# A change to a kernel

A Trainium2 kernel in raw Bass. Each change is traced through the code before it is run; then its result is given, and at the end why.

## The inputs

From the reference program:

~~~python
kernel_name = 'mk_lm_tower_d1_tok_ids256_r4_841f17'
~~~

The reference program's inputs, by name, type and shape:

~~~text
x: int32 [32, 128]
itok_BS_0_255: int32 [32, 128]
itok_BS_0_511: int32 [32, 128]
itok_BS_0_127: int32 [32, 128]
itok_BS_0_63: int32 [32, 128]
itok_BS_0_3: int32 [32, 128]
L0_tok_E_et: float32 [64, 16]
L0_tok_E_fc: float32 [64, 16]
L0_tok_E_sc: float32 [128, 16]
L0_tok_E_of: float32 [128, 16]
L0_tok_E_tt: float32 [64, 16]
L0_tok_E_rc: float32 [4, 16]
L0_tok_W: float32 [64, 96]
L0_tok_b: float32 [64]
L0_tok_gamma: float32 [64]
L0_tok_beta: float32 [64]
L0_attn_Q: float32 [8, 64, 64]
L0_attn_E: float32 [8, 64, 64]
L0_ffn_gamma: float32 [64]
L0_ffn_beta: float32 [64]
L0_ffn_Wr: float32 [64, 8]
L0_ffn_br: float32 [8]
L0_ffn_W1: float32 [8, 64, 128]
L0_ffn_b1: float32 [8, 128]
L0_ffn_W2: float32 [8, 128, 64]
L0_ffn_b2: float32 [8, 64]
~~~

## The kernel

This version passes the check below. Parts that the changes do not touch are left out, as marked.

~~~python
from contextlib import ExitStack
import concourse.bass as bass
from concourse import mybir
P = 128
ALU = mybir.AluOpType
ACT = mybir.ActivationFunctionType
AX = mybir.AxisListType
F32 = mybir.dt.float32
F16 = mybir.dt.float16
BF16 = mybir.dt.bfloat16
I32 = mybir.dt.int32
RMAX = bass.bass_isa.ReduceOp.max
class Steps:
    def __init__(self, eng, sem, base=0, per_iteration=None):
        self.eng, self.sem, self.base, self.n, self.per = eng, sem, base, 0, per_iteration
    def done(self, instruction):
        instruction.then_inc(self.sem, 1)
        self.n += 1
    def settle(self):
        self.eng.wait_ge(self.sem, self.base + self.n)
    def close(self):
        assert self.per is None or self.n == self.per, (self.n, self.per)
def lm_tower(nc, idx, tables, W, b, gamma, beta, Q, E, fgamma, fbeta, Wr, br, W1, b1, W2, b2, out):
    B, S = idx[0].shape
    N = B * S
    NT = N // P
    TG = 4
    NG = NT // TG
    GC = TG * P
    TR = 2 * TG
    D, KW = W.shape
    EMB = KW // len(tables)
    H = Q.shape[0]
    NX, _, FH = W1.shape
    HP = H // 2
    NC = 4
    EPS = 1e-5
    LIFT = (16.0, 1024.0, 1024.0)
# ... lines 39 to 41 left out
    with ExitStack() as ctx:
        def sb(name, shape, dt=F32):
            return ctx.enter_context(nc.sbuf_tensor(name, shape, dt))
        def sem(name):
            return ctx.enter_context(nc.semaphore(name))
        bank = [ctx.enter_context(nc.psum_tensor(f"bank{i}", [P, 512], F32)) for i in range(8)]
# ... lines 48 to 51 left out
        causal_q = sb("causal_q", [P, P])
        ones = sb("ones", [P, P])
        sel = sb("sel", [96, NC * P], BF16)
        row_i = sb("row_i", [P, NC], I32)
# ... lines 56 to 143 left out
        both = sb("both", [P, TR, NX])
# ... lines 145 to 177 left out
        q_done = sem("q_done"); qh_ready = sem("qh_ready"); q_used = sem("q_used")
# ... lines 179 to 191 left out
        N_WGT = 16 * 11
        ROUTE = 19
        OM_BANK = [0, 1, 2, 0, 1, 2, 0, 1]
        def q_bank(g, n):
            return bank[(3, 4, 7, 5)[n]] if isinstance(g, int) and g == 0 else bank[4]
        def a_bank(g, t):
            return bank[0] if isinstance(g, int) and g >= NG - 2 and t == 2 else bank[3]
        def tiles(g):
            return bass.ds(g * TG, TG)
        def wait(eng, s, value):
            if not isinstance(value, int) or value > 0:
                eng.wait_ge(s, value)
        @block.sync
        def _(sp):
            sp.wait_ge(emb_zero, 1)
            for n, (t, (c, r)) in enumerate(zip(tables, place)):
                v = t.shape[0]
                sp.dma_start(emb[r:r + v, c, n * EMB:(n + 1) * EMB], t).then_inc(s_emb, 16)
            for n, a in enumerate(idx):
                sp.dma_start(idx_i[n:n + 1, :], a.rearrange("(a b) s -> a (b s)", a=1)).then_inc(s_idx, 16)
            sp.dma_start(q_raw[0:D, :, :], Q.rearrange("h i j -> i h j")).then_inc(s_q, 16)
            sp.dma_start(q_raw[D:P, :, :], Q.rearrange("h i j -> i h j")).then_inc(s_q, 16)
            sp.dma_start(gam[:, :], gamma.rearrange("(a n) -> a n", a=1).broadcast_to([P, D])).then_inc(s_gam, 16)
            sp.dma_start(bet[:, :], beta.rearrange("(a n) -> a n", a=1).broadcast_to([P, D])).then_inc(s_gam, 16)
            sp.dma_start(e_raw[:, :, :], E.rearrange("h i j -> i h j")).then_inc(s_wgt, 16)
            for a in range(2):
                sp.dma_start(w1_raw[a * D:a * D + D, :, :], W1.rearrange("e d f -> d e f")).then_inc(s_wgt, 16)
                sp.dma_start(wr_raw[a * D:a * D + D, :], Wr).then_inc(s_wgt, 16)
                sp.dma_start(fg[a * D:a * D + D, :], fgamma.rearrange("(d a) -> d a", a=1)).then_inc(s_wgt, 16)
            sp.dma_start(fb[0:D, :], fbeta.rearrange("(d a) -> d a", a=1)).then_inc(s_wgt, 16)
            sp.dma_start(b1_raw[:, :], b1).then_inc(s_wgt, 16)
            sp.dma_start(br_raw[:, :], br.rearrange("(a n) -> a n", a=1)).then_inc(s_wgt, 16)
            sp.dma_start(w2[:, :, :], W2.rearrange("e f d -> f e d")).then_inc(s_wgt, 16)
            sp.wait_ge(b2_zero, 1)
            for k in (0, 8, 32, 40, 64, 72):
                sp.dma_start(b2_raw[k:k + NX, :], b2).then_inc(s_b2, 16)
            out_v = out.rearrange("(g t) p d -> p g t d", t=TG)
            res_v = res[:, :, :].rearrange("p (g t) d -> p g t d", t=TG)
            with sp.Fori(0, NG) as g:
                sp.wait_ge(res_ready, g + 1)
                sp.dma_start(out_v[:, bass.ds(g, 1), :, :].rearrange("p g t d -> p (g t) d"),
                             res_v[:, bass.ds(g, 1), :, :].rearrange("p g t d -> p (g t) d")).then_inc(s_out, 16)
            sp.wait_ge(s_out, 16 * NG)
        @block.gpsimd
        def _(pool):
            st = Steps(pool, pool_step)
            def link(ins):
                st.done(ins)
                st.settle()
            def select(a, pattern, base, slope, compare=ALU.not_equal, fill=1.0):
                link(pool.affine_select(out=a, in_=a, compare_op=compare, fill=fill, base=base, pattern=pattern,
                                        channel_multiplier=slope))
            pool.memset(emb[:, :, :], 0.0).then_inc(emb_zero, 1)
            link(pool.memset(ones[:, :], 1.0))
            pool.sem_inc(s_ones, 1)
            link(pool.memset(ident[:, :], 0.0))
# ... lines 248 to 264 left out
            def convert(k):
                x = slice(2 * k * GC, 2 * (k + 1) * GC)
                pool.tensor_copy(idx_b[0:6, x], idx_i[:, x]).then_inc(idx_more, 1)
# ... lines 268 to 282 left out
            def over(a, g):
                return a[:, g * TG:(g + 1) * TG].unsqueeze(2).broadcast_to([P, TG, D])
# ... lines 285 to 299 left out
                def f(k):
                    return hstats[:, g * TG:(g + 1) * TG, k]
# ... lines 302 to 319 left out
            def normal(g):
                pool.wait_ge(rstd_ready, g - 1)
                wait(pool, s_ready, g)
                pool.wait_ge(s32_ready, g)
                pool.tensor_tensor(sn[:, :, :], h[:, g * TG:(g + 1) * TG, :], over(mean, g), ALU.subtract).then_inc(sn_step, 1)
                pool.wait_ge(sn_step, g - 1)
                pool.tensor_tensor(sn[:, :, :], sn[:, :, :], over(rstd, g), ALU.mult).then_inc(sn_ready, 1)
            def keep(g, u):
                pool.wait_ge(sn_ready, g - 1)
                pool.wait_ge(a_done, (g - 1) * TG)
                pool.tensor_copy(s32[:, u, :, :], sn[:, :, :]).then_inc(s32_ready, 1)
# ... lines 331 to 350 left out
                def f(k):
                    return stats[:, x:y, k]
                def step(ins):
                    lc.done(ins)
                    lc.settle()
# ... lines 356 to 390 left out
        def _(dve):
            st = Steps(dve, dve_setup)
            def link(ins):
                st.done(ins)
                st.settle()
            def row(a):
                return a.rearrange("p a d -> p (a d)")
# ... lines 398 to 423 left out
            def one_hot(g, u):
                for c in range(NC):
                    if c == 0:
                        dve.wait_ge(spread, g * NC + 1)
                        src = bank[0][:, :]
                    else:
                        dve.wait_ge(copied, g * 3 + c)
                        src = idx_c[:, u, c, :]
                    dve.tensor_scalar(hot[:, u, c, :], src, row_id[:, c:c + 1], None, ALU.is_equal).then_inc(hot_ready, 1)
            def z_moments(g):
                dve.wait_ge(z_read, g + 2)
                for t in range(TG):
                    tt = bass.ds(g * TG + t, 1)
                    dve.bn_stats(row(stats[:, tt, :]), row(z[:, tt, :])).then_inc(z_stats, 1)
            def scales(x, y):
                link(dve.tensor_scalar(peak_all[:, x:y], peak_all[:, x:y], 1e-30, None, ALU.max))
                link(dve.tensor_scalar(pow2[:, x:y].bitcast(I32), peak_all[:, x:y].bitcast(I32), 0x7F800000, None,
                                       ALU.bitwise_and))
                link(dve.reciprocal(up[:, x:y], pow2[:, x:y]))
                for k in range(x, y):
                    dve.tensor_scalar(up[:, k:k + 1], up[:, k:k + 1], LIFT[k], None, ALU.mult).then_inc(scale_ready, 1)
                    st.done(dve.tensor_scalar(down[:, k:k + 1], pow2[:, k:k + 1], 1.0 / LIFT[k], None, ALU.mult))
                st.settle()
# ... lines 447 to 459 left out
                def f(k):
                    return stats[:, a:b, k]
# ... lines 462 to 472 left out
            def over(a, x, y):
                return a[:, x:y].unsqueeze(2).broadcast_to([P, y - x, D])
            def add_eps(x, y):
                dve.tensor_scalar(tmp[:, x:y], var[:, x:y], EPS, None, ALU.add).then_inc(batch_var, 1)
            def embed_scalars(x, y, root, n):
                dve.wait_ge(batch_sd, root)
                dve.reciprocal(rstd1[:, x:y], tmp2[:, x:y]).then_inc(ln1_ready, 1)
                dve.wait_ge(ln1_ready, n)
            def h_moments(g):
                wait(dve, h_ready, g)
                for t in range(TG):
                    tt = bass.ds(g * TG + t, 1)
                    dve.bn_stats(row(hstats[:, tt, :]), row(h[:, tt, :])).then_inc(h_stats, 1)
            def first_normal(g):
                x, y = g * TG, (g + 1) * TG
                ch.done(dve.tensor_tensor(s32[:, g, :, :], h[:, x:y, :], over(mean, x, y), ALU.subtract))
                ch.settle()
                dve.tensor_tensor(s32[:, g, :, :], s32[:, g, :, :], over(rstd, x, y), ALU.mult).then_inc(s32_ready, 1)
                dve.wait_ge(s32_ready, g + 1)
                twice = s32[:, g, :, :].unsqueeze(2).broadcast_to([P, TG, 2, D])
                wait(dve, t_done, g)
                ch.done(dve.tensor_copy(s16[:, :, 0:2, :], twice))
                ch.settle()
                dve.tensor_tensor(s16[:, :, 2:4, :], twice, s16[:, :, 0:2, :], ALU.subtract).then_inc(s_ready, 1)
            NA = (NG - 4) * TG
# ... lines 498 to 534 left out
            def mask(g, t):
                wait(dve, a_done, (g - 1) * TG + t + 1)
                dve.wait_ge(om_done, g * TG + t + 1)
                for n in (2 * t, 2 * t + 1):
                    dve.tensor_tensor(om8[:, n, :, :], bank[5 + OM_BANK[n]][:, :].rearrange("p (h t) -> p h t", t=P),
                                      causal_q[:, :].unsqueeze(1).broadcast_to([P, HP, P]), ALU.mult).then_inc(om_ready, 1)
            def back(g, src):
                dve.wait_ge(back_done, g + 1)
                dve.tensor_tensor(h[:, tiles(g), :], h[:, tiles(g), :],
                                  src.rearrange("p (t d) -> p t d", d=D), ALU.add).then_inc(back_ready, 1)
            def sum_stats(g):
                dve.wait_ge(back_ready, g + 1)
                for t in range(TG):
                    tt = bass.ds(g * TG + t, 1)
                    dve.bn_stats(row(stats[:, tt, :]), row(h[:, tt, :])).then_inc(h2_stats, 1)
            def deviation(g):
                dve.wait_ge(sd_ready, g - 1)
                dve.reciprocal(rstd[:, tiles(g)], sd[:, tiles(g)]).then_inc(rstd_ready, 1)
            def s_lower(g):
                dve.wait_ge(s_hi_ready, g - 1)
                dve.tensor_tensor(s16[:, :, 2:4, :], sn[:, :, :].unsqueeze(2).broadcast_to([P, TG, 2, D]),
                                  s16[:, :, 0:2, :], ALU.subtract).then_inc(s_ready, 1)
            def q_lower(g, u, n):
                dve.wait_ge(qh_ready, g * HP + n + 1)
                dve.tensor_tensor(ql[:, u, n, :], q_bank(g, n)[:, :], qh[:, u, n, :], ALU.subtract).then_inc(q_used, 1)
            def expert_input(g, u):
                dve.wait_ge(xn_ready, g + 1)
                dve.wait_ge(x_hi, g + 1)
                dve.tensor_tensor(x16[:, u, :, 1, :], z[:, tiles(g), :], x16[:, u, :, 0, :],
                                  ALU.subtract).then_inc(x_ready, 1)
# ... lines 565 to 567 left out
                def wide(a):
                    return a[:, :].unsqueeze(2).broadcast_to([P, TR, NX])
# ... lines 570 to 617 left out
            def attend(g, u, first=False):
                left = NG - 1 - g if isinstance(g, int) else NG
                mask(g, 0)
                if left == 0:
                    dve.wait_ge(w1_hi_ready, 2)
                    dve.scalar_tensor_tensor(out=w1_lo[:, :, :], in0=w1_raw[:, :, :], scalar=up[:, 1:2],
                                             in1=w1_hi[:, :, :], op0=ALU.mult, op1=ALU.subtract).then_inc(w1_ready, 1)
                    dve.scalar_tensor_tensor(out=wr_lo[:, :], in0=wr_raw[:, :], scalar=up[:, 2:3],
                                             in1=wr_hi[:, :], op0=ALU.mult, op1=ALU.subtract).then_inc(w1_ready, 1)
                if left >= 1:
                    q_lower(g + 1, 1 - u, 0)
                if left >= 2:
                    deviation(g + 2)
                mask(g, 1)
                if left >= 1:
                    q_lower(g + 1, 1 - u, 1)
                if left == 1:
                    dve.wait_ge(s_amax, 2)
                    scales(1, 3)
                if left == 0:
                    expert_input(0, 0)
                mask(g, 2)
                if left >= 1:
                    q_lower(g + 1, 1 - u, 2)
                if not first:
                    back(g - 1, bank[1][:, 256:512])
                if left == 0:
                    expert_input(1, 1)
                if left >= 2:
                    s_lower(g + 2)
                if left >= 3:
                    h_moments(g + 3)
                mask(g, 3)
                if left >= 1:
                    q_lower(g + 1, 1 - u, 3)
                if left and not first:
                    sum_stats(g - 1)
# ... lines 655 to 693 left out
            def finish(g):
                dve.wait_ge(fin_done, g + 1)
                dve.tensor_tensor(res[:, tiles(g), :], h[:, tiles(g), :],
                                  bank[7][:, 0:256].rearrange("p (t d) -> p t d", d=D), ALU.add).then_inc(res_ready, 1)
            def gated(g, e, first=False):
                dve.wait_ge(hid_ready, g * NX + e + 1)
                dve.wait_ge(w_done, g * NX + e + 1)
                if not first:
                    dve.wait_ge(y_part, (g - 1) * NX + e + 1)
                dve.tensor_tensor(hw[:, e, :], hid[:, e, :], bank[3 + e % 2][:, :], ALU.mult).then_inc(hw_ready, 1)
                if e == 4 and not first:
                    finish(g - 1)
            SLOTS = {5: (0, 2), 6: (2, 5), 7: (5, 7), 8: (7, 10), 9: (10, 12), 10: (12, 15), 11: (15, 17), 12: (17, 19)}
            def experts(p, first=False, more=True):
                for n in range(2 * NX):
                    if more and n < 2:
                        expert_input(p * 2 + 2 + n, n)
                    gated(p * 2 + n // NX, n % NX, first and n < NX)
                    if more and n in SLOTS:
                        for k in range(*SLOTS[n]):
                            route(p + 1, k, bank[2])
            experts(0, first=True)
            with dve.Fori(1, NG // 2 - 1) as p:
                experts(p)
            experts(NG // 2 - 1, more=False)
            finish(NG - 1)
        @block.scalar
        def _(act):
            act.dma_start(w_raw[:, :], W).then_inc(s_w, 16)
            act.dma_start(wT[KW:KW + 1, :], b.rearrange("(a n) -> a n", a=1)).then_inc(s_emb, 16)
            act.wait_ge(s_ones, 1)
            act.activation(tmp2[:, 0:1], ones[:, 0:1], ACT.Sqrt)
            for c in range(NC):
                act.wait_ge(pe_embT, c + 1)
                act.activation(embT[:, c, :], bank[1 + c][0:KW + 1, 0:P],
                               ACT.Copy).then_inc(embT_ready if c < NC - 1 else zT_read, 1)
            act.wait_ge(s_idx, 96)
            act.wait_ge(idx_zero, 1)
            for g in range(2):
                act.activation(idx_b[0:6, g * GC:(g + 1) * GC], idx_i[:, g * GC:(g + 1) * GC],
                               ACT.Copy).then_inc(idx_ready, 1)
            def copies(g, u, first=False):
                for c in range(1, NC):
                    if not first:
                        act.wait_ge(hot_ready, (g - 2) * NC + c + 1)
                    act.wait_ge(spread, g * NC + c + 1)
                    act.activation(idx_c[:, u, c, :], bank[c][:, :], ACT.Copy).then_inc(copied, 1)
            def zT_copy(g, u):
                act.wait_ge(zt_done, g + 1)
                act.activation(zT[:, u, :], bank[4 + u][:, :], ACT.Copy).then_inc(zT_read, 1)
            def z_copy(g):
                act.wait_ge(z_done, g + 1)
                act.activation(z[:, tiles(g), :], bank[6][:, 0:TG * D].rearrange("p (t d) -> p t d", d=D),
                               ACT.Copy).then_inc(z_read, 1)
            copies(0, 0, True)
            copies(1, 1, True)
            act.wait_ge(scale_ready, 1)
            act.activation(q_hi[:, :], q_raw[:, :, :].rearrange("p h j -> p (h j)"), ACT.Copy,
                           scale=up[:, 0:1]).then_inc(q_hi_ready, 1)
            with act.Fori(1, NG // 2 - 1) as i:
                for u in range(2):
                    zT_copy(i * 2 + u - 2, u)
                    copies(i * 2 + u, u)
                    z_copy(i * 2 + u - 2)
            def root(n, x, y):
                act.wait_ge(batch_var, n)
                act.activation(tmp2[:, x:y], tmp[:, x:y], ACT.Sqrt).then_inc(batch_sd, 1)
            NA = (NG - 4) * TG
            zT_copy(NG - 4, 0)
            copies(NG - 2, 0)
            z_copy(NG - 4)
            zT_copy(NG - 3, 1)
            root(1, 0, NA)
            copies(NG - 1, 1)
            z_copy(NG - 3)
            zT_copy(NG - 2, 0)
            z_copy(NG - 2)
            zT_copy(NG - 1, 1)
            root(2, 0, 2 * TG)
            def deviation(g):
                act.wait_ge(var_ready, g - 1)
                act.activation(sd[:, tiles(g)], var[:, tiles(g)], ACT.Sqrt).then_inc(sd_ready, 1)
            def sT_copy(g, u):
                act.wait_ge(t_done, g + 1)
                wait(act, q_done, (g - 1) * HP)
                act.activation(sTm[:, u, :], bank[0][:, 0:256].bitcast(F16), ACT.Copy).then_inc(sTm_ready, 1)
                wait(act, om_done, (g - 1) * TG)
                act.activation(sTh[:, u, :], bank[0][:, 256:512].bitcast(F16), ACT.Copy).then_inc(sT_ready, 1)
                act.activation(sTl[:, u, :], bank[1][:, 0:256].bitcast(F16), ACT.Copy).then_inc(sT_ready, 1)
            def s_upper(g):
                act.wait_ge(sn_ready, g - 1)
                act.wait_ge(t_done, g)
                act.activation(s16[:, :, 0:2, :], sn[:, :, :].unsqueeze(2).broadcast_to([P, TG, 2, D]),
                               ACT.Copy).then_inc(s_hi_ready, 1)
            def q_upper(g, u, n):
                act.wait_ge(q_done, g * HP + n + 1)
                wait(act, om_done, (g - 1) * TG)
                act.activation(qh[:, u, n, :], q_bank(g, n)[:, :], ACT.Copy).then_inc(qh_ready, 1)
            def a_copy(g, t):
                act.wait_ge(a_done, g * TG + t + 1)
                wait(act, r_done, g)
                act.activation(aT[:, :, t * P:(t + 1) * P], a_bank(g, t)[:, :].rearrange("p (a t) -> p a t", t=P),
                               ACT.Copy).then_inc(a_ready, 1)
            def r_copy(g):
                act.wait_ge(r_done, g + 1)
                act.activation(rT[:, :], bank[2][:, :], ACT.Copy).then_inc(bank2_read, 1)
            def attend(g, u, first=False):
                left = NG - 1 - g if isinstance(g, int) else NG
                if left >= 1:
                    q_upper(g + 1, 1 - u, 0)
                if left >= 2:
                    deviation(g + 2)
                if not first:
                    r_copy(g - 1)
                if left >= 1:
                    q_upper(g + 1, 1 - u, 1)
                if left == 0:
                    x_upper(0, 0)
                    x_upper(1, 1)
                a_copy(g, 0)
                if left >= 2:
                    s_upper(g + 2)
                if left >= 1:
                    q_upper(g + 1, 1 - u, 2)
                a_copy(g, 1)
                if left >= 1:
                    q_upper(g + 1, 1 - u, 3)
                if left == 0:
                    xT_copy(0, bank[4])
                a_copy(g, 2)
                if left == 0:
                    xT_copy(1, bank[4])
                if left >= 2:
                    sT_copy(g + 2, u)
                a_copy(g, 3)
            sT_copy(0, 0)
            z_copy(NG - 1)
            for n in range(HP):
                q_upper(0, 0, n)
            sT_copy(1, 1)
            attend(0, 0, first=True)
            root(3, NA, NT)
            act.wait_ge(pe_bias, 1)
            act.activation(w1_raw[:, :, :], w1_raw[:, :, :], ACT.Copy, scale=fg[:, 0:1]).then_inc(w1_scaled, 1)
            act.activation(wr_raw[:, :], wr_raw[:, :], ACT.Copy, scale=fg[:, 0:1]).then_inc(w1_scaled, 1)
            with act.Fori(0, (NG - 4) // 2) as i:
                for u in (1, 0):
                    attend(i * 2 + (1 if u else 2), u)
            attend(NG - 3, 1)
            attend(NG - 2, 0)
            act.wait_ge(batch_sd, 3)
            act.activation(tmp2[:, 0:1], ones[:, 0:1], ACT.Gelu)
            act.wait_ge(scale_ready, 3)
            act.activation(wr_hi[:, :], wr_raw[:, :], ACT.Copy, scale=up[:, 2:3]).then_inc(w1_hi_ready, 1)
            act.activation(w1_hi[:, :, :], w1_raw[:, :, :], ACT.Copy, scale=up[:, 1:2]).then_inc(w1_hi_ready, 1)
            def x_upper(g, u):
                act.wait_ge(xn_ready, g + 1)
                wait(act, xt_done, g - 1)
                act.activation(x16[:, u, :, 0, :], z[:, tiles(g), :], ACT.Copy).then_inc(x_hi, 1)
            def xT_copy(g, src):
                act.wait_ge(xt_done, g + 1)
                act.activation(xT[:, bass.ds(g * GC, GC)], src[:, 0:256].bitcast(F16), ACT.Copy).then_inc(xT_ready, 1)
            def tanh_gap(p):
                act.wait_ge(dve_gate, p * ROUTE + 9)
                act.activation(tanh[:, :], gap[:, :], ACT.Tanh, scale=0.5).then_inc(tanh_ready, 1)
            attend(NG - 1, 1)
            def gelu(g, e, first=False):
                act.wait_ge(hid_done, g * NX + e + 1)
                if not first:
                    act.wait_ge(hw_ready, (g - 1) * NX + e + 1)
                act.activation(hid[:, e, :], bank[e % 2][:, :], ACT.Gelu, bias=b1_f[:, e:e + 1],
                               scale=down[:, 1:2]).then_inc(hid_ready, 1)
            def gT_copy(g, u):
                act.wait_ge(gt_done, g + 1)
                wait(act, w_done, (g - 1) * NX)
                act.activation(gT[:, u, :], bank[7][0:96, 256:512].bitcast(F16), ACT.Copy).then_inc(gT_ready, 1)
            def yT_copy(g, u):
                act.wait_ge(y_part, (g + 1) * NX)
                wait(act, fin_done, g)
                act.activation(yT[:, :], bank[5 + u][:, :], ACT.Copy).then_inc(yT_ready, 1)
            def experts(p, first=False, more=True):
                for n in range(2 * NX):
                    u, e = n // NX, n % NX
                    g = p * 2 + u
                    start = first and u == 0
                    if start and e == 0:
                        x_upper(2, 0)
                        gelu(0, 0, True)
                        r_copy(NG - 1)
                        tanh_gap(0)
                        continue
                    if more and n in ((4, 6) if start else (2, 4)):
                        xT_copy(g + 2 + (n == (6 if start else 4)), bank[2])
                    if more and n == NX + 2:
                        tanh_gap(p + 1)
                    if more and n < 2:
                        x_upper(p * 2 + 2 + n, n)
                    gelu(g, e, start)
                    if start and e == 2:
                        gT_copy(0, 0)
                    if e == 1 and not start:
                        yT_copy(g - 1, 1 - u)
                    if n == (7 if start else 6) or (more and n == 2 * NX - 2):
                        gT_copy(g + 1, 1 - u)
            experts(0, first=True)
            with act.Fori(1, NG // 2 - 1) as p:
                experts(p)
            experts(NG // 2 - 1, more=False)
            yT_copy(NG - 1, 1)
        @block.tensor
        def _(pe):
            def stay_warm(n):
                for _ in range(n):
                    pe.matmul(bank[7][:, 0:P], ones[:, :], ones[:, :], start=True, stop=True)
            pe.wait_ge(w_sum, 1)
            pe.wait_ge(s_ones, 1)
            pe.matmul(bank[0][:, 0:1], ones[0:D, :], w_abs[:, :], start=True, stop=True).then_inc(pe_wabs, 1)
            stay_warm(0)
            pe.wait_ge(s_id, 1)
            pe.wait_ge(s_emb, 16 * 7)
            pe.wait_ge(one_ready, 1)
            for c in range(NC):
                pe.transpose(bank[1 + c][0:KW + 1, 0:P], emb[:, c, :], ident[:, :]).then_inc(pe_embT, 1)
            pe.wait_ge(w_ready, 1)
            pe.transpose(bank[5][0:KW, 0:D], w_pos[:, :], ident[0:D, 0:D]).then_inc(pe_embT, 1)
            stay_warm(0)
            pe.wait_ge(embT_ready, 4)
            pe.wait_ge(zT_read, 1)
            for c in range(NC):
                mm = pe.matmul(bank[6][:, c * D:(c + 1) * D], embT[:, c, :], wT[:, :], start=True, stop=True)
            mm.then_inc(pe_tab, 1)
            def spread_idx(g, first=False):
                for c in range(NC):
                    if not first:
                        if c == 0:
                            pe.wait_ge(hot_ready, (g - 1) * NC + 1)
                        else:
                            pe.wait_ge(copied, (g - 1) * 3 + c)
                    pe.matmul(bank[c][:, :], sel[:, c * P:(c + 1) * P],
                              idx_b[:, g * GC:(g + 1) * GC] if isinstance(g, int) else idx_b[:, bass.ds(g * GC, GC)],
                              start=True, stop=True).then_inc(spread, 1)
            def look_up(g, u):
                pe.wait_ge(hot_ready, (g + 1) * NC)
                wait(pe, zT_read, g)
                for c in range(NC):
                    pe.matmul(bank[4 + u][:, :], tab[:, c, 0:2, :].rearrange("p k d -> p (k d)"), hot[:, u, c, :],
                              start=(c == 0), stop=False)
                for c in range(NC):
                    o = c % 2 * D
                    mm = pe.matmul(bank[4 + u][o:o + D, :], tab[:, c, 2, :], hot[:, u, c, :],
                                   start=False, stop=(c >= NC - 2))
                mm.then_inc(zt_done, 1)
            def fold_z(g, u):
                pe.wait_ge(zT_read, g + 2)
                pe.wait_ge(z_read, g + 1)
                for t in range(TG):
                    mm = pe.matmul(bank[6][:, t * D:(t + 1) * D], zT[:, u, t * P:(t + 1) * P], fold[:, :],
                                   start=True, stop=True)
                mm.then_inc(z_done, 1)
            pe.wait_ge(idx_ready, 1)
            pe.wait_ge(s_sel, 1)
            spread_idx(0, True)
            stay_warm(0)
            pe.wait_ge(idx_ready, 2)
            spread_idx(1)
            pe.wait_ge(tab_ready, 1)
            look_up(0, 0)
            pe.wait_ge(fold_ready, 1)
            with pe.Fori(1, NG // 2 - 1) as i:
                pe.wait_ge(idx_more, i)
                for u in range(2):
                    spread_idx(i * 2 + u)
                    fold_z(i * 2 + u - 2, u)
                    look_up(i * 2 + u - 1, 1 - u)
            pe.wait_ge(idx_more, NG // 2 - 1)
            spread_idx(NG - 2)
            fold_z(NG - 4, 0)
            look_up(NG - 3, 1)
            spread_idx(NG - 1)
            fold_z(NG - 3, 1)
            look_up(NG - 2, 0)
            fold_z(NG - 2, 0)
            look_up(NG - 1, 1)
            def turn(g):
                pe.wait_ge(s_ready, g + 1)
                wait(pe, back_ready, g - 2)
                wait(pe, sT_ready, 2 * g)
                for dst, k in ((bank[0][:, 0:256], 1), (bank[0][:, 256:512], 0), (bank[1][:, 0:256], 2)):
                    for t in range(TG):
                        mm = pe.transpose(dst[:, t * 64:(t + 1) * 64].bitcast(F16),
                                          s16[:, t, k:k + 2, :].rearrange("p k d -> p (k d)"), ident16[:, :])
                mm.then_inc(t_done, 1)
            def project(g, u, n):
                pe.wait_ge(sTm_ready, g + 1)
                wait(pe, q_used, g * HP + n if not isinstance(g, int) or g > 0 else 0)
                for k, w in enumerate((q_hi, q_lo)):
                    mm = pe.matmul(q_bank(g, n)[:, :], w[:, n * P:(n + 1) * P], sTm[:, u, :],
                                   start=(k == 0), stop=(k == 1))
                mm.then_inc(q_done, 1)
            def omega(g, u, t):
                wait(pe, om_ready, g * 2 * TG + [0, 1, 3, 5][t])
                if t == 0:
                    pe.wait_ge(sT_ready, 2 * (g + 1))
                    pe.wait_ge(q_used, (g + 1) * HP)
                tt = slice(t * P, (t + 1) * P)
                for k, (sx, qx) in enumerate(((sTh, qh), (sTh, ql), (sTl, qh))):
                    for par in range(2):
                        r = slice(par * D, par * D + D)
                        mm = pe.matmul(bank[5 + OM_BANK[2 * t + par]][:, :], sx[r, u, tt], qx[r, u, :, tt],
                                       start=(k == 0), stop=(k == 2))
                mm.then_inc(om_done, 1)
            def weigh(g, u, t):
                if t == 0:
                    pe.wait_ge(s32_ready, g + 1)
                free = t - 1 if isinstance(g, int) and g >= NG - 2 and t >= 2 else t
                wait(pe, a_ready, g * TG + free)
                pe.wait_ge(om_ready, (g * TG + t + 1) * 2)
                for par in range(2):
                    mm = pe.matmul(a_bank(g, t)[par * D:par * D + D, :], s32[:, u, t, :],
                                   om8[:, 2 * t + par, :, :].rearrange("p a t -> p (a t)"), start=True, stop=True)
                mm.then_inc(a_done, 1)
            def mix(g):
                pe.wait_ge(a_ready, (g + 1) * TG)
                pe.wait_ge(bank2_read, g + 1)
                for n in range(HP):
                    o = n % 2 * D
                    mm = pe.matmul(bank[2][o:o + D, :], eT[:, n, :], aT[:, n, :], start=(n < 2), stop=(n >= 2))
                mm.then_inc(r_done, 1)
            def back(g, dst):
                pe.wait_ge(bank2_read, g + 2)
                for t in range(TG):
                    mm = pe.matmul(dst[:, t * D:(t + 1) * D], rT[:, t * P:(t + 1) * P], fold[:, :],
                                   start=True, stop=True)
                mm.then_inc(back_done, 1)
            def turn_x(g, u, dst):
                pe.wait_ge(x_ready, g + 1)
                wait(pe, xT_ready, g)
                for t in range(TG):
                    mm = pe.transpose(dst[:, t * 64:(t + 1) * 64].bitcast(F16),
                                      x16[:, u, t, :, :].rearrange("p k d -> p (k d)"), ident16[:, :])
                mm.then_inc(xt_done, 1)
            def logits(g, u, p, dst):
                pe.wait_ge(xT_ready, g + 1)
                wait(pe, dve_gate, p * ROUTE - (ROUTE - 1))
                for t in range(TG):
                    o = dst[:, 256 + (u * TG + t) * NX:256 + (u * TG + t + 1) * NX]
                    x = xT[:, bass.ds(g * GC + t * P, P)]
                    pe.matmul(o, x, wr_hi[:, :], start=True, stop=False)
                    mm = pe.matmul(o, x, wr_lo[:, :], start=False, stop=True)
                mm.then_inc(lg_done, 1)
            def hidden(g, e):
                wait(pe, hid_ready, g * NX + e - 1)
                rhs = xT[:, g * GC:(g + 1) * GC] if isinstance(g, int) else xT[:, bass.ds(g * GC, GC)]
                for k, w in enumerate((w1_hi, w1_lo)):
                    mm = pe.matmul(bank[e % 2][:, :], w[:, e, :], rhs, start=(k == 0), stop=(k == 1))
                mm.then_inc(hid_done, 1)
            def attend(g, u, first=False):
                left = NG - 1 - g if isinstance(g, int) else NG
                omega(g, u, 0)
                if left >= 1:
                    project(g + 1, 1 - u, 0)
                if not first:
                    mix(g - 1)
                omega(g, u, 1)
                if left >= 1:
                    project(g + 1, 1 - u, 1)
                weigh(g, u, 0)
                if not first:
                    back(g - 1, bank[1][:, 256:512])
                omega(g, u, 2)
                if left >= 1:
                    project(g + 1, 1 - u, 2)
                weigh(g, u, 1)
                if left == 0:
                    turn_x(0, 0, bank[4])
                omega(g, u, 3)
                if left >= 1:
                    project(g + 1, 1 - u, 3)
                if left == 0:
                    pe.wait_ge(w1_ready, 2)
                    logits(0, 0, 0, bank[4])
                weigh(g, u, 2)
                if left >= 2:
                    turn(g + 2)
                if left == 0:
                    turn_x(1, 1, bank[4])
                weigh(g, u, 3)
                if left == 0:
                    logits(1, 1, 0, bank[4])
                    hidden(0, 0)
            def fold_beta():
                pe.wait_ge(s_wgt, N_WGT)
                pe.wait_ge(beta_ready, 1)
                pe.transpose(bank[2][:, 0:NX], b1_raw[:, :], ident[0:NX, 0:NX])
                for e in range(NX):
                    pe.matmul(bank[2][:, NX + e:NX + e + 1], w1_raw[0:D, e, :], fb[0:D, 0:1], start=True, stop=True)
                pe.matmul(bank[2][:, 2 * NX:3 * NX], beta_row[:, :], wr_raw[0:D, :], start=True, stop=False)
                pe.matmul(bank[2][:, 2 * NX:3 * NX], ones[0:1, :], br_raw[:, :], start=False, stop=True)
                for n in range(HP):
                    mm = pe.transpose(bank[2][:, 256 + n * D:256 + (n + 1) * D],
                                      e_raw[:, 2 * n:2 * n + 2, :].rearrange("p h d -> p (h d)"), ident[0:D, 0:D])
                mm.then_inc(pe_bias, 1)
            fold_beta()
            stay_warm(4)
            turn(0)
            pe.wait_ge(q_ready, 1)
            fold_z(NG - 1, 1)
            for n in range(HP):
                project(0, 0, n)
            turn(1)
            pe.wait_ge(z_read, NG + 1)
            attend(0, 0, first=True)
            with pe.Fori(0, (NG - 4) // 2) as i:
                for u in (1, 0):
                    attend(i * 2 + (1 if u else 2), u)
            for g in range(NG - 3, NG):
                attend(g, g % 2)
            mix(NG - 1)
            pe.wait_ge(back_ready, NG - 1)
            hidden(0, 1)
            back(NG - 1, bank[6][:, 0:256])
            def turn_gate(g, p):
                pe.wait_ge(dve_gate, (p + 1) * ROUTE)
                wait(pe, res_ready, g - 1)
                for t in range(TG):
                    src = gate16[:, bass.ds(g * TG + t, 1), :, :, :].rearrange("p a x y e -> p (a x y e)")
                    mm = pe.transpose(bank[7][0:96, 256 + t * 64:256 + (t + 1) * 64].bitcast(F16), src, ident16[:, :])
                mm.then_inc(gt_done, 1)
            def spread_gate(g, u, e):
                if e == 0:
                    pe.wait_ge(gT_ready, g + 1)
                wait(pe, hw_ready, g * NX + e - 1)
                pe.matmul(bank[3 + e % 2][:, :], sel_w[:, e, :], gT[:, u, :], start=True, stop=True).then_inc(w_done, 1)
            def outer(g, u, e):
                pe.wait_ge(hw_ready, g * NX + e + 1)
                o = e % 2 * D
                if e == 0:
                    wait(pe, yT_ready, g - 1)
                    pe.matmul(bank[5 + u][0:D, :], b2_p[:, :], gT[:, u, :], start=True, stop=False)
                mm = pe.matmul(bank[5 + u][o:o + D, :], w2[:, e, :], hw[:, e, :], start=(e == 1), stop=(e >= NX - 2))
                mm.then_inc(y_part, 1)
            def finish(g):
                pe.wait_ge(yT_ready, g + 1)
                for t in range(TG):
                    mm = pe.matmul(bank[7][:, t * D:(t + 1) * D], yT[:, t * P:(t + 1) * P], fold[:, :],
                                   start=True, stop=True)
                mm.then_inc(fin_done, 1)
            def experts(p, first=False, more=True):
                if first:
                    hidden(0, 2)
                    turn_gate(0, 0)
                    hidden(0, 3)
                for n in range(2 * NX):
                    u, e = n // NX, n % NX
                    g = p * 2 + u
                    start = first and u == 0
                    if not start:
                        hidden(g, e)
                    elif 2 <= e < NX - 2:
                        hidden(g, e + 2)
                    spread_gate(g, u, e)
                    if e >= 2:
                        outer(g, u, e - 2)
                    elif not start:
                        outer(g - 1, 1 - u, NX - 2 + e)
                    if more and n in (1, 3):
                        turn_x(g + 2 + n // 2, n // 2, bank[2])
                    if more and n in (2, 4):
                        logits(g + 1 + n // 2, n // 2 - 1, p + 1, bank[2])
                    if e == 4 and not start:
                        finish(g - 1)
                    if n == 6:
                        turn_gate(g + 1, p)
                    if more and n == 2 * NX - 2:
                        turn_gate(g + 1, p + 1)
            pe.wait_ge(b2_ready, 3)
            pe.wait_ge(gate_zero, 1)
            experts(0, first=True)
            with pe.Fori(1, NG // 2 - 1) as p:
                experts(p)
            experts(NG // 2 - 1, more=False)
            outer(NG - 1, 1, NX - 2)
            outer(NG - 1, 1, NX - 1)
            finish(NG - 1)
_INS = ['x', 'itok_BS_0_255', 'itok_BS_0_511', 'itok_BS_0_127', 'itok_BS_0_63', 'itok_BS_0_3',
        'L0_tok_E_et', 'L0_tok_E_fc', 'L0_tok_E_sc', 'L0_tok_E_of', 'L0_tok_E_tt', 'L0_tok_E_rc',
        'L0_tok_W', 'L0_tok_b', 'L0_tok_gamma', 'L0_tok_beta', 'L0_attn_Q', 'L0_attn_E',
        'L0_ffn_gamma', 'L0_ffn_beta', 'L0_ffn_Wr', 'L0_ffn_br', 'L0_ffn_W1', 'L0_ffn_b1', 'L0_ffn_W2', 'L0_ffn_b2']
def kernel(**inputs):
    import numpy as _np
    import concourse.bacc as _bacc
    from concourse import mybir as _mybir
    from concourse.bass_utils import run_bass_kernel_spmd as _run
    nc = _bacc.Bacc("TRN2", target_bir_lowering=False, num_devices=1)
    arrays, args = {}, []
    for name in _INS:
        a = _np.ascontiguousarray(inputs[name])
        arrays[f"in_{name}_dram"] = a
        args.append(nc.dram_tensor(f"in_{name}_dram", a.shape, _mybir.dt.from_np(a.dtype), kind="ExternalInput").ap())
    B, S = inputs['x'].shape
    D = inputs['L0_tok_W'].shape[0]
    out = nc.dram_tensor("out_dram", (B, S, D), _mybir.dt.float32, kind="ExternalOutput").ap()
    lm_tower(nc, args[0:6], args[6:12], *args[12:], out)
    r = _run(nc, [arrays], core_ids=[0])
    return r.results[0]["out_dram"]
~~~

## The check

Each version is built for the chip and then run in the instruction-level simulator with its race detector on. The run must end, and the outputs must be finite and agree with the reference within bounds. A version can fail by a data race, a semaphore race, a deadlock, NaN or inf, wrong values, a read of memory that it has not written, or a refusal by the build. The simulator fills memory that was never written with NaN and refuses most reads of bytes that still belong to an earlier tile. The race detector takes semaphore waits and drains, with what follows from them, as order. Queue order serves between TensorE's matmuls and transposes, except in the row-tile case below; on another engine it does not order a compute instruction's write after an earlier compute instruction's read, whatever the distance. It also counts as data races, when nothing orders them, two engines on one PSUM bank and 32-partition quadrant, reads included; two matmuls from different row tiles of one tiling mode into one bank and quadrant; and two Pool instructions in which different Q7 cores both read or both write the same 16 partitions, the cores being counted from each operand's start partition. A wait on an engine's compute instruction covers its earlier compute instructions. Most reads of SBUF or PSUM bytes last written under another tensor's name are refused, padding included.

## Change 1, to the kernel above

~~~diff
--- before.py
+++ after.py
@@ -902,9 +902,9 @@
             yT_copy(NG - 1, 1)
         @block.tensor
         def _(pe):
-            def stay_warm(n):
+            def stay_warm(n, free=7):
                 for _ in range(n):
-                    pe.matmul(bank[7][:, 0:P], ones[:, :], ones[:, :], start=True, stop=True)
+                    pe.matmul(bank[free][:, 0:P], ones[:, :], ones[:, :], start=True, stop=True)
             pe.wait_ge(w_sum, 1)
             pe.wait_ge(s_ones, 1)
             pe.matmul(bank[0][:, 0:1], ones[0:D, :], w_abs[:, :], start=True, stop=True).then_inc(pe_wabs, 1)
@@ -1093,8 +1093,9 @@
                     mm = pe.transpose(bank[2][:, 256 + n * D:256 + (n + 1) * D],
                                       e_raw[:, 2 * n:2 * n + 2, :].rearrange("p h d -> p (h d)"), ident[0:D, 0:D])
                 mm.then_inc(pe_bias, 1)
+            stay_warm(4)
             fold_beta()
-            stay_warm(4)
+            stay_warm(0)
             turn(0)
             pe.wait_ge(q_ready, 1)
             fold_z(NG - 1, 1)
@@ -1102,6 +1103,7 @@
                 project(0, 0, n)
             turn(1)
             pe.wait_ge(z_read, NG + 1)
+            stay_warm(6, 6)
             attend(0, 0, first=True)
             with pe.Fori(0, (NG - 4) // 2) as i:
                 for u in (1, 0):
~~~

### Trace

1. The diff, hunk by hunk.
 - Hunk 1: `stay_warm` gains `free=7` and writes `bank[free][:, 0:P]`. Calls without the second argument keep bank 7.
 - Hunk 2: `stay_warm(4)` now stands before `fold_beta()`, and `stay_warm(0)` takes its old place. This touches bank 7, columns 0..127, and reads `ones`.
 - Hunk 3: `stay_warm(6, 6)` is added after `pe.wait_ge(z_read, NG + 1)` and before `attend(0, 0, first=True)`. Six matmuls write bank 6, columns 0..127. No semaphore is added or removed.

2. Operands. `ones` is [128, 128] F32, so K=128, M=128, N=128. The output is 512 bytes per partition, inside one 2 KiB bank. Both operands are SBUF and the output is PSUM fp32, the same instruction form as before. `range(0)` emits nothing. The early `stay_warm(0)` calls stay empty.

3. Is `ones` written before these reads? `link(pool.memset(ones[:, :], 1.0))` settles, then `pool.sem_inc(s_ones, 1)`. The tensor queue has already run `pe.wait_ge(s_ones, 1)` ahead of its first matmul. The later printed uses on ACT (`ones[:, 0:1]` for Sqrt and Gelu) and in `fold_beta` are reads. No printed line rewrites `ones`, so the later reading position meets no writer.

4. Hunk 2, bank 7 at the earlier place. The four matmuls now follow `look_up(NG - 1, 1)`, which writes bank 5. Earlier TensorE destinations are bank 0 (`w_abs`), 1..4 (`embT`), 5 (`w_pos`), 6 (table and `fold_z`), 0..3 (`spread_idx`) and 4/5 (`look_up`). Bank 7 has no earlier matmul output, so no engine has a result there to read. The printed readers of bank 7 are `q_upper(0,0,2)`/`q_lower(0,0,2)`, the masks, `finish` and `gT_copy`. All of them wait, directly or through ACT's `qh_ready`, on semaphores raised by later matmuls or transposes.

5. Did `stay_warm(4)` depend on the waits it has now jumped over, `s_wgt` and `beta_ready`? Those guard `b1_raw`, `w1_raw`, `fb` and `beta_row`, none of which it uses. `fold_beta` still executes its own waits. The next bank 7 writer is `project(0, 0, 2)`, K=128 and `start=(k == 0)`, later on the same queue. Its readers wait for `q_done` 3, which covers the earlier matmuls. Closed by `act.wait_ge(q_done, g * HP + n + 1)`.

6. Hunk 3: is bank 6 free? `fold_z(g)` waits `z_read >= g+1` and `z_copy(g)` increments once, so there is one increment before `z_copy(0)`, for the table in bank 6. The total after `z_copy(NG-1)` is NG+1. ACT runs `z_copy(NG - 1)` after `sT_copy(0, 0)`. The added matmuls sit after `pe.wait_ge(z_read, NG + 1)`, so ACT's last read of bank 6 has completed. `z_moments` reads `z` in SBUF, not the bank.

7. Does anything still needed lie in bank 6? `turn(1)` writes banks 0 and 1, and `project(0, 0, n)` writes 3, 4, 7 and 5. Only `fold_z(NG-1, 1)` left data in bank 6, and it has been copied out. Clearing its written-bits harms no open group.

8. Next use: `omega(0, 0, 0)` writes par 0 to bank 5 and par 1 to bank 6. Par 1 uses `r = slice(64, 128)`, the row tile at 64 with K=64, while the warm-up uses the full 128 rows. Is this a row-tile conflict? The check names different row tiles of one tiling mode. A full-array matmul is the 128-row mode, not the row-0 tile of the 64-row mode. The Trainium skill's PSUM page likewise ties the measured collision to different row tiles of one tiling mode, and its TensorE page says matmuls start and complete in program order. The pair does not meet that condition.

9. Could stale ones be added into the omega result? For t=0, par=1 the first matmul has `start=(k == 0)`, covering all 128 partitions and 512 columns of bank 6. The next two accumulate onto that. The warm values are overwritten, and `mask(0, 0)` reads only after `dve.wait_ge(om_done, ...)` reaches 1, which also covers the six matmuls.

10. The loop and tail. The loop body calls no `stay_warm`. Middle trips reuse bank 6 through the unchanged `om_ready` waits, and the last `back(NG - 1, bank[6][:, 0:256])` is unchanged. No wait was removed, so counts and progress stay as they were.

11. The omitted DVE set-up lines include the table copy from bank 6. Its increment is established by the count in step 6; the lines themselves are not visible.

12. Forecast: a pass. The riskiest new access is the bank 6 write just before `omega(0, 0, 0)`. It is closed on the reader side by `pe.wait_ge(z_read, NG + 1)` and on the value side by `start=(k == 0)`. The small remaining doubt is the full-array to row-tile neighbourhood in step 8.

Verdict before the run: it passes the check (chance of passing: 93 in 100).

### Result

The version passed the check.

## Why change 1 passed

A near version failed with a data race:

~~~text
PsumBankConflict: PSUM bank conflict (core 0): Activation READ(bank7) and the earlier PE WRITE(bank7) both use PSUM bank 7, partitions 0-31, and nothing orders them: the earlier instruction is PE instruction #192 and engine Activation is only synchronized with PE instructions through #175.
Prior Instruction I-2922 :  PE Matmult out=[dt.float32@bank7_set:[[512, 128], [1, 128]]] in=[dt.float32@ones_set:[[128, 128], [1, 128]], dt.float32@ones_set:[[128, 128], [1, 128]]] start_tensor_calc=True stop_tensor_calc=True tile_size=(128, 128) tile_position=(0, 0) 
[cut]
~~~

From that version to this one:

~~~diff
--- before.py
+++ after.py
@@ -903,7 +903,7 @@
         @block.tensor
         def _(pe):
-            def stay_warm(n):
+            def stay_warm(n, free=7):
                 for _ in range(n):
-                    pe.matmul(bank[7][:, 0:P], ones[:, :], ones[:, :], start=True, stop=True)
+                    pe.matmul(bank[free][:, 0:P], ones[:, :], ones[:, :], start=True, stop=True)
             pe.wait_ge(w_sum, 1)
             pe.wait_ge(s_ones, 1)
@@ -1103,6 +1103,6 @@
                 project(0, 0, n)
             turn(1)
-            stay_warm(6)
             pe.wait_ge(z_read, NG + 1)
+            stay_warm(6, 6)
             attend(0, 0, first=True)
             with pe.Fori(0, (NG - 4) // 2) as i:
~~~

The easiest place to break was the set of warm-up matmuls just before `attend(0, 0, first=True)`.

The near version ran `stay_warm(6)` on bank 7 after `project(0, 0, n)`. That bank holds the n = 2 projection (`(3, 4, 7, 5)[n]`), which `q_upper(0, 0, 2)` still has to read. Its wait `act.wait_ge(q_done, g * HP + n + 1)` asks for 3. That covers the projection but nothing issued later.

The message agrees. An Activation read of bank 7 is synchronised with PE only through #175, while the PE write, `ones` times `ones`, is #192. The message names no ACT line; `q_upper(0, 0, 2)` is the likely one. The rule comes from the check and the message: two engines on one PSUM bank and quadrant need an order.

This version writes bank 6 instead, after `pe.wait_ge(z_read, NG + 1)`. The last copy out of that bank, `z_copy(NG - 1)`, raises `z_read` to that value. The next user, `omega(0, 0, 0)`, opens its par 1 group in bank 6 with `start=(k == 0)` over the whole output. `mask(0, 0)` reads only after `om_done` reaches 1.

The four moved matmuls on bank 7 still precede `project(0, 0, 2)`, and its first readers wait for that projection.

The trace in hindsight. The forecast was right. Step 6 decided it: bank 6 is free because `z_read` reaches NG + 1 only with `z_copy(NG - 1)`. Step 9 closed the value side, and steps 4 and 5 the moved bank 7 matmuls. Step 6 inferred the one table increment of `z_read` from the waits, and step 11 said that its lines are left out. The pass agrees with that inference. It also settles for this checker the doubt in step 8: a full-array matmul followed by a 64-row tile matmul in bank 6 was accepted. The chip was not run on that pair.

To carry over. When filler matmuls are added or moved, check that the chosen PSUM bank holds no result another engine has still to read at that point, and that a wait already executed by TensorE covers that bank's last reader.
